# A change to a kernel

A Trainium2 kernel in Tile for eight cores. Each change is traced through the code before it is run; then its result is given, and at the end why.

## The inputs

From the reference program:

~~~python
kernel_name = 'mk_audio_tower_d1_tok_audfeat512_r4_6cce78'
~~~

The reference program's inputs, by name, type and shape, before any split over the cores:

~~~text
x: bfloat16 [64, 750, 128]
L0_tok_W: bfloat16 [128, 2048]
L0_tok_b: bfloat16 [128]
L0_attn_gamma: bfloat16 [128]
L0_attn_beta: bfloat16 [128]
L0_attn_wq1: bfloat16 [512, 128]
L0_attn_wqd: bfloat16 [512, 3]
L0_attn_wk1: bfloat16 [512, 128]
L0_attn_wkd: bfloat16 [512, 3]
L0_attn_wv1: bfloat16 [512, 128]
L0_attn_wvd: bfloat16 [512, 3]
L0_attn_wout: bfloat16 [128, 512]
L0_ffn_gate_weight: bfloat16 [16, 128]
L0_ffn_w1: bfloat16 [16, 512, 128]
L0_ffn_w2: bfloat16 [16, 128, 512]
~~~

## The kernel

This version passes the check below.

~~~python
import concourse.bass as bass
from concourse import mybir
ALU = mybir.AluOpType
ACTF = mybir.ActivationFunctionType
AX = mybir.AxisListType
BF = mybir.dt.bfloat16
F32 = mybir.dt.float32
I32 = mybir.dt.int32
U16 = mybir.dt.uint16
U32 = mybir.dt.uint32
H16 = mybir.dt.float16
AXES = ("core_a", "core_b", "hbm")
NB = 8
N = 93
G = 2
GT = 4 * N
TT = 124
NT = 6
E = 16
XW = 832
NEG = -3.0e38
def input_shard_spec():
    return {
        "x": (AXES, None, None),
        "L0_ffn_w1": (AXES, None, None),
        "L0_ffn_w2": (AXES, None, None),
    }
def bc(ap, axis, n):
    a = ap.unsqueeze(axis)
    shape = list(a.shape)
    shape[axis] = n
    return a.to_broadcast(shape)
def kernel(tc, ins, outs):
    nc = tc.nc
    x, out = ins["x"], outs[0]
    with tc.sbuf_pool(name="const", bufs=1) as C, tc.sbuf_pool(name="work", bufs=1) as S, \
            tc.psum_pool(name="ps", bufs=1) as PP:
        serial = [0]
        rot = {"A": [4, 5], "S": [0, 1, 2, 3], "O": [6, 7]}
        turn = {"A": 0, "S": 0, "O": 0}
        def bank(b, shape, dt, name):
            serial[0] += 1
            return PP.tile(shape, dt, offset=2048 * b, tag="%s_%d" % (name, serial[0]), name=name)
        def psX(x):
            def alloc(shape, dt, name):
                b = rot[x][turn[x] % len(rot[x])]
                turn[x] += 1
                return bank(b, shape, dt, name)
            return alloc
        psA, psS, psO = psX("A"), psX("S"), psX("O")
        V, A, GP, PE = nc.vector, nc.scalar, nc.gpsimd, nc.tensor
        A.preload_act_table_set("natural_log_exp_and_others")
        order = tc.manual_schedule(engines={mybir.EngineType.PE, mybir.EngineType.DVE, mybir.EngineType.Activation,
                                          mybir.EngineType.Pool})
        order.__enter__()
        Wn = S.tile([128, 2048], BF, name="Wn", tag="Wn")
        xs = S.tile([128, 8, 1024], BF, name="xs", tag="big")
        def xload(q):
            nc.sync.dma_start(
                out=xs[0:93, 2 * q:2 * q + 2, :],
                in_=x[2 * q:2 * q + 2, 0:744, :].rearrange("b (c r) d -> c b (r d)", r=8))
        wd, wn = {}, {}
        for nm in ("q", "k", "v"):
            wd[nm] = S.tile([128, 4, 3], BF, name="w%sd" % nm)
            wn[nm] = S.tile([128, 4, 128], BF, name="w%sn" % nm)
        def wload(nm):
            nc.sync.dma_start(out=wn[nm][:], in_=ins["L0_attn_w%s1" % nm].rearrange("(t p) d -> p t d", p=128))
        def wdload(nm):
            nc.sync.dma_start(out=wd[nm][:], in_=ins["L0_attn_w%sd" % nm].rearrange("(t p) j -> p t j", p=128))
        xload(0)
        nc.sync.dma_start(out=xs[93:94, :, 0:768], in_=x[:, 744:750, :].rearrange("b (o r) d -> o b (r d)", o=1))
        nc.sync.dma_start(out=Wn[:], in_=ins["L0_tok_W"][:, :])
        xload(1)
        wdload("q")
        wdload("k")
        xload(2)
        vecs = S.tile([128, 3], BF, name="vecs")
        for i, nm in enumerate(("L0_tok_b", "L0_attn_gamma", "L0_attn_beta")):
            nc.sync.dma_start(out=vecs[:, i:i + 1], in_=ins[nm].rearrange("(p o) -> p o", o=1))
        xload(3)
        wload("q")
        wload("k")
        wdload("v")
        wload("v")
        w1n = S.tile([128, 2, 4, 128], BF, name="w1n")
        nc.sync.dma_start(out=w1n[:], in_=ins["L0_ffn_w1"].rearrange("e (p q) d -> p e q d", q=4))
        w2n = S.tile([128, 2, 512], BF, name="w2n")
        nc.sync.dma_start(out=w2n[:], in_=ins["L0_ffn_w2"].rearrange("e d f -> d e f"))
        won = S.tile([128, 512], BF, name="won")
        nc.sync.dma_start(out=won[:], in_=ins["L0_attn_wout"][:, :])
        gn = S.tile([16, 128], BF, name="gn")
        nc.sync.dma_start(out=gn[:], in_=ins["L0_ffn_gate_weight"][:, :])
        warm = C.tile([128, 512], BF, name="warm")
        V.memset(warm[:], 0.0)
        ident = C.tile([128, 128], BF, name="ident")
        GP.memset(ident[:], 1.0)
        GP.affine_select(out=ident[:], in_=ident[:], compare_op=ALU.is_equal, fill=0.0, base=0,
                         pattern=[[-1, 128]], channel_multiplier=1)
        iotaj = C.tile([128, N], F32, name="iotaj")
        GP.iota(iotaj[:], [[1, N]], base=0, channel_multiplier=0, allow_small_or_imprecise_dtypes=True)
        onesd = C.tile([128, 128], BF, name="onesd")
        V.memset(onesd[:], 1.0 / 128.0)
        ones = C.tile([128, 128], BF, name="ones")
        V.memset(ones[:], 1.0)
        onesh = C.tile([128, 64], H16, name="onesh")
        V.memset(onesh[:], 1.0)
        eps2 = C.tile([128, 1], F32, name="eps2")
        V.memset(eps2[:], 1e-10)
        mhalf = C.tile([TT, 3], F32, name="mhalf")
        GP.memset(mhalf[:], -0.5)
        pTr = [S.tile([128, GT], H16, name="pT%d" % i) for i in range(8)]
        for t in pTr:
            V.memset(t[:], 0.0)
        vt = [S.tile([128, 4, 512], H16, name="v%d" % g) for g in range(G)]
        identh = C.tile([128, 128], H16, name="identh")
        V.tensor_copy(identh[:], ident[:])
        identI = C.tile([128, 144], F32, name="identI")
        identf = identI[:, 0:128]
        V.tensor_copy(identf, ident[:])
        alib = C.tile([128, 8, N], H16, name="alib")
        for h in range(8):
            V.tensor_scalar_mul(alib[:, h, :], iotaj[:], float(2.0 ** -(h + 1)))
        er = C.tile([128, 4], F32, name="er")
        V.tensor_reduce(out=er[96:128], in_=identI[96:128, 96:112].rearrange("p (c b) -> p c b", b=4), axis=AX.X, op=ALU.add)
        dr = C.tile([32, 4], F32, name="dr")
        V.tensor_reduce(out=dr[:], in_=identI[0:32, 0:16].rearrange("p (c b) -> p b c", b=4), axis=AX.X, op=ALU.add)
        V.tensor_scalar_add(dr[:], dr[:], identI[0:32, 16:17])
        w1all = S.tile([128, 8, 1024], BF, name="w1all")
        w2all = S.tile([128, 8, 1024], BF, name="w2all")
        h2s = S.tile([TT, NT, 128], BF, name="h2s")
        h2all = S.tile([TT, 8, NT * 128], BF, name="h2all")
        rts = S.tile([48, 3 * TT + 4], BF, name="rts")
        rtall = S.tile([48, 8, 3 * TT + 4], BF, name="rtall")
        ysend = S.tile([16, 128], F32, name="ysend")
        yall = S.tile([128, 128], F32, name="yall")
        WT = S.tile([128, 16, 128], BF, name="WT", tag="WT")
        xT = [S.tile([128, 4, 8, 94], BF, name="xT%d" % g, tag="xT%d" % g) for g in range(G)]
        for g in range(G):
            GP.memset(xT[g][:, :, 6:8, 93:94], 0.0)
        xnT = [S.tile([128, 4, N + 2], H16, name="xnT%d" % g) for g in range(G)]
        h0T = [S.tile([128, 4 + GT], F32, name="h0T%d" % g) for g in range(G)]
        OT = {}
        for g in range(G):
            GP.memset(xnT[g][:, :, 0:2], 0.0)
            GP.memset(h0T[g][:, GT:], 0.0)
            for hh in range(4):
                OT[g, hh] = S.tile([128, 4 + GT], H16, name="OT%d%d" % (g, hh))
        cl = C.tile([128, 8, N], H16, name="cl")
        cr = [C.tile([128, 4, N], H16, name="cr%d" % i) for i in range(2)]
        bm = C.tile([128, 8, N], BF, name="bm")
        delta = C.tile([32, 4, N], H16, name="delta")
        vecf = C.tile([128, 3], F32, name="vecf")
        wdf = S.tile([128, 4, 3], F32, name="wdf")
        def warmup(n):
            ps = psA([128, 512], F32, "ps_warm")
            for _ in range(n):
                PE.matmul(ps[:], lhsT=warm[:, 0:128], rhs=warm[:], start=True, stop=True, skip_group_check=True)
        def perm(t):
            return t[:, 0:GT].rearrange("q (i p) -> q p i", i=3)
        def tokens(ap):
            return ap.rearrange("q (p i) -> q p i", i=3)
        Wv = Wn[:].rearrange("e (d p) -> e d p", p=16)
        cpy = {"V": V.tensor_copy, "A": A.copy}
        def wtrans(half, eng):
            ps = psS([128, 8, 128], BF, "ps_W")
            for p in range(8):
                PE.transpose(ps[:, p, :], Wv[:, :, half * 8 + p], ident[:])
            cpy[eng](WT[:, half * 8:half * 8 + 8, :], ps[:])
        def xtrans(b, eng):
            t = xT[b // 4][:, b % 4]
            ps = psS([128, 8, 94], BF, "ps_x")
            for r in range(8):
                k = 94 if r < 6 else 93
                PE.transpose(ps[:, r, 0:k], xs[0:k, b, r * 128:(r + 1) * 128], ident[0:k, 0:k])
            def evac():
                cpy[eng[0]](t[:, 0:6, :], ps[:, 0:6, :])
                cpy[eng[-1]](t[:, 6:8, 0:93], ps[:, 6:8, 0:93])
            return evac
        toks = {}
        def tok(g):
            toks[g] = psO([128, 4, N], F32, "ps_tok")
            for p in range(16):
                o, r = divmod(p, 8)
                PE.matmul(toks[g][:], lhsT=WT[:, p, :], rhs=xT[g][:, :, r, o:o + N], start=(p == 0), stop=(p == 15))
        lnst = {}
        def ln1a(g, later=False):
            psf = toks[g][:].rearrange("p a b -> p (a b)")
            h0b = S.tile([128, GT], BF, name="h0b", bufs=2)
            V.tensor_scalar_add(h0b[:], psf, vecf[:, 0:1])
            A.activation(perm(h0T[g]), tokens(psf), ACTF.Identity, bias=vecf[:, 0:1])
            def mean():
                pm = (psO if g else psA)([128, GT], F32, "ps_mean")
                PE.matmul(pm[:], lhsT=onesd[:], rhs=h0b[:], start=True, stop=True)
                lnst[g] = pm
            return mean if later else mean()
        def ln1b(g):
            pm = lnst[g]
            xc = S.tile([128, GT], F32, name="xc", bufs=2)
            V.tensor_sub(tokens(xc[:]), perm(h0T[g]), tokens(pm[:]))
            sq = S.tile([128, GT], BF, name="sq", bufs=2)
            A.activation(sq[:], xc[:], ACTF.Square)
            pv = (psO if g else psA)([128, GT], F32, "ps_var")
            PE.matmul(pv[:], lhsT=onesd[:], rhs=sq[:], start=True, stop=True)
            lnst[g] = xc, pv
        def ln1c(g):
            xc, pv = lnst[g]
            lnv = S.tile([128, GT], F32, name="lnv", bufs=2)
            A.activation(lnv[:], pv[:], ACTF.Ln, bias=eps2[:], scale=1.0 + 1e-5)
            A.activation(lnv[:], lnv[:], ACTF.Exp, scale=-0.5)
            lnst[g] = xc, lnv
        def ln1d(g):
            xc, lnv = lnst[g]
            V.tensor_mul(xc[:], xc[:], lnv[:])
            V.tensor_scalar(out=xnT[g][:, :, 2:N + 2], in0=xc[:].rearrange("p (b n) -> p b n", b=4),
                            scalar1=vecf[:, 1:2], scalar2=vecf[:, 2:3], op0=ALU.mult, op1=ALU.add)
        wT = {nm: [S.tile([128, 3, 128], H16, name="w%sT%d" % (nm, t)) for t in range(4)] for nm in ("q", "k")}
        wT["v"] = S.tile([128, 3, 512], H16, name="wvT")
        dgs = {}
        dgall = S.tile([128, 12, 3, 128], BF, name="dg", tag="dg")
        def diag(nm):
            for t in range(4):
                dg = dgall[:, 4 * "qkv".index(nm) + t]
                if nm == "q":
                    for j in range(3):
                        V.tensor_scalar(out=dg[:, j, :], in0=ident[:], scalar1=wdf[:, t, j:j + 1], scalar2=None,
                                        op0=ALU.mult)
                else:
                    GP.tensor_tensor(out=dg, in0=bc(ident[:], 1, 3), in1=bc(wd[nm][:, t, :], 2, 128), op=ALU.mult)
                dgs[nm, t] = dg
        def wprep(nm, t, eng, psP):
            ps = psP([128, 3, 128], F32, "ps_w")
            PE.matmul(ps[:], lhsT=wn[nm][:, t, :], rhs=dgs[nm, t], start=True, stop=True)
            return lambda: cpy[eng](wT[nm][:, :, t * 128:(t + 1) * 128] if nm == "v" else wT[nm][t][:], ps[:])
        qT, kT = {}, {}
        def qk(g, t, engs):
            for nm, dst, eng in (("q", qT, engs[0]), ("k", kT, engs[1])):
                ps = psA([128, 4, N], F32, "ps_qk")
                for j in range(3):
                    PE.matmul(ps[:], lhsT=wT[nm][t][:, j, :], rhs=xnT[g][:, :, j:j + N], start=(j == 0), stop=(j == 2))
                d = S.tile([128, 4, N], H16, name="%sT%d%d" % (nm, g, t))
                cpy[eng](d[:], ps[:])
                dst[g, t] = d
        def vproj(g, b, eng):
            ps = psA([N, 512], F32, "ps_v")
            for j in range(3):
                PE.matmul(ps[:], lhsT=xnT[g][:, b, j:j + N], rhs=wT["v"][:, j, :], start=(j == 0), stop=(j == 2))
            cpy[eng](vt[g][0:N, b, :], ps[:])
        negs = {}
        for g in range(G):
            for hf in range(2):
                negs[g, hf] = S.tile([N, 32], H16, name="negm%d%d" % (g, hf))
                GP.memset(negs[g, hf][:], 0.0)
                GP.memset(negs[g, hf][:, 16:17], 1.0)
        def rowmax(g, hf):
            pss = [psS([N, 512], F32, "ps_s") for _ in range(4)]
            for c in range(4):
                PE.matmul(pss[c][:, 0:GT].rearrange("p (b j) -> p b j", b=4), lhsT=ident[:, 0:N],
                          rhs=bc(bm[:, 4 * hf + c, :], 1, 4), start=True, stop=False, skip_group_check=True)
            for hh in range(2):
                for b in range(4):
                    for par in range(2):
                        pb = 64 * par
                        PE.matmul(pss[2 * hh + par][:, b * N:(b + 1) * N], lhsT=qT[g, 2 * hf + hh][pb:pb + 64, b, :],
                                  rhs=kT[g, 2 * hf + hh][pb:pb + 64, b, :], start=False, stop=(b == 3),
                                  skip_group_check=True)
            for c in range(4):
                V.tensor_reduce(out=negs[g, hf][:, 4 * c:4 * c + 4],
                                in_=pss[c][:, 0:GT].rearrange("p (b j) -> p b j", b=4),
                                axis=AX.X, op=ALU.max, negate=True)
        def rowmaxT(g, hf, psP=None):
            pt = (psP or psA)([32, N], H16, "ps_nm")
            PE.transpose(pt[:], negs[g, hf][:], identh[0:N, 0:N])
            V.tensor_tensor(out=cr[hf][96:128], in0=bc(pt[:], 1, 4), in1=delta[:], op=ALU.mult)
        def scores(g, hf):
            pss = [psS([N, 512], F32, "ps_st") for _ in range(4)]
            for c in range(4):
                PE.matmul(pss[c][:, 0:GT], lhsT=cl[:, 4 * hf + c, :], rhs=cr[hf][:].rearrange("p b j -> p (b j)"),
                          start=True, stop=False, skip_group_check=True)
            for hh in range(2):
                for b in range(4):
                    for par in range(2):
                        pb = 64 * par
                        PE.matmul(pss[2 * hh + par][:, b * N:(b + 1) * N], lhsT=kT[g, 2 * hf + hh][pb:pb + 64, b, :],
                                  rhs=qT[g, 2 * hf + hh][pb:pb + 64, b, :], start=False, stop=(b == 3),
                                  skip_group_check=True)
            for c in range(4):
                A.activation(pTr[4 * hf + c][0:N], pss[c][:, 0:GT], ACTF.Exp)
        def pv(g, hh, psP):
            pu = psP([128, 512], F32, "ps_u")
            po = psP([128, 512], F32, "ps_o")
            for par in range(2):
                pb = 64 * par
                PE.matmul(pu[pb:pb + 64, 0:GT], lhsT=onesh[:, 0:64], rhs=pTr[2 * hh + par][:],
                          start=True, stop=True, skip_group_check=True)
            for b in range(4):
                for par in range(2):
                    pb = 64 * par
                    h = 2 * hh + par
                    PE.matmul(po[pb:pb + 64, b * N:(b + 1) * N], lhsT=vt[g][:, b, h * 64:h * 64 + 64],
                              rhs=pTr[2 * hh + par][:, b * N:(b + 1) * N], start=True, stop=True,
                              skip_group_check=True)
            rec = S.tile([128, GT], F32, name="rec", bufs=3)
            A.activation(rec[:], pu[:, 0:GT], ACTF.Ln)
            A.activation(rec[:], rec[:], ACTF.Exp, scale=-1.0)
            return lambda: V.tensor_mul(perm(OT[g, hh]), tokens(po[:, 0:GT]), tokens(rec[:]))
        iota16 = C.tile([128, E], F32, name="iota16")
        xn2 = {}
        oh = S.tile([TT, 2, NT, E], F32, name="oh")
        M = [S.tile([TT, 3, E + 1], BF, name="M%d" % g) for g in range(G)]
        dl = S.tile([TT, NT], F32, name="dl")
        v8 = S.tile([TT, NT, 8], F32, name="v8")
        i8 = S.tile([TT, NT, 8], U32, name="i8")
        wog = S.tile([128, 4, 144], H16, name="wog")
        wlo = S.tile([128, 4, 16], H16, name="wlo")
        hps, rsts = {}, {}
        def begin(g, b):
            hps[g] = bank(b, [128, 3, 144], F32, "ps_h1")
            for i in range(3):
                PE.matmul(hps[g][:, i, :], lhsT=h0T[g][:, TT * i:TT * i + 128], rhs=identI[:], start=(i == 0), stop=False,
                          skip_group_check=True)
        def accum(g, t):
            for i in range(3):
                w = OT[g, t][:, TT * i:TT * i + 128]
                PE.matmul(hps[g][:, i, :], lhsT=w, rhs=wog[:, t, :], start=False, stop=False, skip_group_check=True)
                PE.matmul(hps[g][:, i, 128:144], lhsT=w, rhs=wlo[:, t, :], start=False, stop=(t == 3), skip_group_check=True)
        def gate(g):
            ks = slice(3 * g, 3 * g + 3)
            for i in range(3):
                V.max(v8[:, 3 * g + i, :], hps[g][0:TT, i, 128:144])
            for i in range(3):
                V.max_index(i8[:, 3 * g + i, :], v8[:, 3 * g + i, :], hps[g][0:TT, i, 128:144])
            V.tensor_tensor(out=oh[:, :, ks, :], in0=bc(bc(iota16[0:TT, :], 1, 3), 1, 2),
                            in1=bc(i8[:, ks, 0:2].rearrange("p k a -> p a k"), 3, E), op=ALU.is_equal)
            V.tensor_tensor(out=M[g][:, :, 1:E + 1], in0=oh[:, 0, ks, :], in1=oh[:, 1, ks, :], op=ALU.add)
        def ln2stats(g):
            st = S.tile([TT, 3, 6], F32, name="st", bufs=2)
            mv = S.tile([TT, 3, 2], F32, name="mv", bufs=2)
            for i in range(3):
                V.bn_stats(st[:, i, :], hps[g][0:TT, i, 0:128])
            return st, mv
        def ln2aggr(g, stmv):
            st, mv = stmv
            for i in range(3):
                V.bn_aggr(mv[:, i, :], st[:, i, :])
            rst = S.tile([TT, 3], F32, name="rst", bufs=2)
            GP.tensor_scalar_add(rst[:], mv[:, :, 1], 1e-5)
            GP.tensor_tensor(out=rst[:], in0=rst[:], in1=mhalf[:], op=ALU.pow)
            rsts[g] = mv, rst
        def ln2(g):
            ks = slice(3 * g, 3 * g + 3)
            mv, rst = rsts[g]
            nmr = S.tile([TT, 3], F32, name="nmr", bufs=2)
            GP.tensor_tensor(out=nmr[:], in0=mv[:, :, 0], in1=rst[:], op=ALU.mult)
            GP.tensor_scalar_mul(nmr[:], nmr[:], -1.0)
            for i in range(3):
                t = S.tile([TT, 128], H16, name="xn2_%d" % (3 * g + i))
                A.activation(t[:], hps[g][0:TT, i, 0:128], ACTF.Identity, bias=nmr[:, i:i + 1], scale=rst[:, i:i + 1])
                xn2[3 * g + i] = t
        def route(g):
            ks = slice(3 * g, 3 * g + 3)
            GP.tensor_tensor(out=dl[:, ks], in0=v8[:, ks, 0], in1=v8[:, ks, 1], op=ALU.subtract)
            GP.tensor_tensor(out=dl[:, ks], in0=dl[:, ks], in1=rsts[g][1][:], op=ALU.mult)
        GP.affine_select(out=bm[:], in_=alib[:], compare_op=ALU.is_ge, fill=NEG, base=0,
                         pattern=[[0, 8], [-1, N]], channel_multiplier=1)
        for t in cr:
            GP.memset(t[:], 0.0)
            GP.affine_select(out=t[:], in_=t[:], compare_op=ALU.is_ge, fill=-60000.0, base=0,
                             pattern=[[0, 4], [1, N]], channel_multiplier=-1)
        diag("k")
        GP.memset(vt[0][:], 0.0)
        diag("v")
        GP.memset(vt[1][:], 0.0)
        xg, win, indB, indS, offs, hot = {}, {}, {}, {}, {}, {}
        CH = ((0, 512), (512, 256))
        why = "a count of experts that end at or before the block, clamped to 0..15; a slot number, 0..744"
        for g in range(G):
            xg[g] = S.tile([128, XW], H16, name="xg%d" % g)
            GP.memset(xg[g][:, 768:XW], 0.0)
        def posmm(g, b):
            pp = bank(b, [128, 68], F32, "ps_pos")
            cum = pp[0:TT, 17:68]
            for k in range(3):
                PE.matmul(pp[:, 0:17], lhsT=ones[0:TT, :], rhs=M[g][:, k, :], start=(k == 0), stop=(k == 2),
                          skip_group_check=True)
            PE.matmul(cum, lhsT=Utri[0:TT, 0:TT], rhs=M[g][:].rearrange("p k e -> p (k e)"), start=False, stop=False,
                      skip_group_check=True)
            for k, q in ((1, 0), (2, 0), (2, 1)):
                PE.matmul(cum[:, 17 * k:17 * k + 17], lhsT=ones[0:TT, 0:TT], rhs=M[g][:, q, :], start=False,
                          stop=(q == 1), skip_group_check=True)
            return pp
        pk = {}
        def pos(g, pp):
            off = S.tile([128, 17], F32, name="off%d" % g)
            V.tensor_tensor_scan(out=off[:], data0=onesf[:], data1=pp[:, 0:17], initial=0.0, op0=ALU.mult, op1=ALU.add)
            offs[g] = off
            ps = S.tile([TT, 3, E], F32, name="pos%d" % g)
            V.tensor_tensor(out=ps[:], in0=pp[0:TT, 17:68].rearrange("p (k e) -> p k e", k=3)[:, :, 1:17],
                            in1=bc(off[0:TT, 0:16], 1, 3), op=ALU.add)
            tmp = S.tile([TT, 2, 3, E], F32, name="tmp%d" % g)
            V.tensor_tensor(out=tmp[:], in0=oh[:, :, 3 * g:3 * g + 3, :], in1=bc(ps[:], 1, 2), op=ALU.mult)
            pk[g] = S.tile([TT, 2, 3], F32, name="pk%d" % g)
            V.tensor_reduce(out=pk[g][:], in_=tmp[:], axis=AX.X, op=ALU.add)
        def blocks(g):
            le = S.tile([1, 11, E], F32, name="le%d" % g)
            V.tensor_tensor(out=le[:], in0=bc(offs[g][0:1, 1:17], 1, 11), in1=bc(blk[0:1, 1:12], 2, E), op=ALU.is_le)
            ebf = S.tile([1, 11], F32, name="ebf%d" % g)
            V.tensor_reduce(out=ebf[:], in_=le[:], axis=AX.X, op=ALU.add)
            eb = S.tile([1, 11], I32, name="eb%d" % g)
            V.tensor_scalar_min(eb[:], ebf[:], 15.0)
            offi = S.tile([1, E], I32, name="offi%d" % g)
            V.tensor_copy(offi[:], offs[g][0:1, 0:16])
            return eb, offi
        def inds(g):
            off, end = offs[g][:, 0:16], offs[g][:, 1:17]
            c1 = S.tile([128, 6, E], F32, name="c1", bufs=2)
            GP.tensor_tensor(out=c1[:], in0=bc(slt[:], 2, E), in1=bc(off, 1, 6), op=ALU.subtract)
            GP.tensor_single_scalar(c1[:], c1[:], 64.0, op=ALU.is_ge)
            c2 = S.tile([128, 6, E], F32, name="c2", bufs=2)
            GP.tensor_tensor(out=c2[:], in0=bc(end, 1, 6), in1=bc(slt[:], 2, E), op=ALU.subtract)
            GP.tensor_single_scalar(c2[:], c2[:], 0.0, op=ALU.is_gt)
            indB[g] = S.tile([128, 6, E], BF, name="indB%d" % g)
            GP.tensor_tensor(out=indB[g][:], in0=c1[:], in1=c2[:], op=ALU.mult)
            c3 = S.tile([128, E], F32, name="c3", bufs=2)
            GP.tensor_tensor(out=c3[:], in0=end, in1=off, op=ALU.subtract)
            GP.tensor_scalar(out=c3[:], in0=c3[:], scalar1=row64[:, 0:1], scalar2=None, op0=ALU.is_gt)
            indS[g] = S.tile([128, 8, E], BF, name="indS%d" % g)
            GP.tensor_tensor(out=indS[g][:], in0=pat[:], in1=bc(c3[:], 1, 8), op=ALU.mult)
        ENG = {"V": mybir.EngineType.DVE, "G": mybir.EngineType.Pool}
        engs = {"V": V, "G": GP}
        def regload(ap, n, top):
            return nc.values_load_multi_w_load_instructions(ap, engines=(ENG[n],), min_val=0, max_val=top,
                                                            skip_runtime_bounds_check_because=why)[1]
        wb = {}
        def weights(g, eb, lo=0, hi=11):
            if not wb:
                wb[0] = wb[1] = S.tile([128, 11, 512], BF, name="wb", tag="dg")
            r = regload(eb[0:1, lo:hi], "G", 15)
            for i in range(lo, hi):
                GP.tensor_copy(wb[g][:, i, :].bitcast(F32), w1f[:, bass.ds(r[i - lo], 1), :].bitcast(F32))
        def windows(g, offi, n, lo, hi):
            r = regload(offi[0:1, lo:hi], n, 744)
            for e in range(lo, hi):
                engs[n].tensor_copy(win[g][:, e, :], xg[g][:, bass.ds(r[e - lo], 64)])
        def onehots(g, c):
            lo, w = CH[c]
            if not hot:
                hot["big"] = S.tile([128, 2, 6, 512], H16, name="onehot", tag="big")
            big = hot["big"][:, (2 * g + c) % 2]
            for k in range(3):
                for a in range(2):
                    V.tensor_scalar(out=big[0:TT, 2 * k + a, 0:w], in0=iotaS[0:TT, lo:lo + w],
                                    scalar1=pk[g][:, a, k:k + 1], scalar2=None, op0=ALU.is_equal)
            hot[g, c] = big
        def gather(g, c, b):
            lo, w = CH[c]
            pg = bank(b, [128, 512], F32, "ps_xg")
            for k in range(3):
                for a in range(2):
                    PE.matmul(pg[:, 0:w], lhsT=xn2[3 * g + k][:], rhs=hot[g, c][0:TT, 2 * k + a, 0:w],
                              start=(k == 0 and a == 0), stop=(k == 2 and a == 1))
            def evac(eng):
                cpy[eng](xg[g][:, lo:lo + w], pg[:, 0:w])
            return evac
        w1f = w1all[:].rearrange("p r (e f) -> p (r e) f", e=2)
        def base(g, P, b):
            ps = bank(b, [128, 2, 512], F32, "ps_h")
            hb = S.tile([128, 2, 512], BF, name="hb", bufs=4)
            for u in range(2):
                for hf in range(2):
                    B = 4 * P + 2 * u + hf
                    PE.matmul(ps[64 * hf:64 * hf + 64, u, :], lhsT=xg[g][:, 64 * B:64 * B + 64],
                              rhs=wb[g][:, max(B - 1, 0), :], start=True, stop=True, skip_group_check=True)
            A.activation(hb[:], ps[:], ACTF.Silu)
            return [(hb[:, u, :], indB[g][:, 2 * P + u, :]) for u in range(2)]
        def starts(g, P, b):
            ps = bank(b, [128, 2, 512], F32, "ps_h")
            hb = S.tile([128, 2, 512], BF, name="hb", bufs=4)
            for u in range(2):
                for hf in range(2):
                    e = 4 * P + 2 * u + hf
                    PE.matmul(ps[64 * hf:64 * hf + 64, u, :], lhsT=win[g][:, e, :], rhs=w1f[:, e, :], start=True, stop=True,
                              skip_group_check=True)
            A.activation(hb[:], ps[:], ACTF.Silu)
            return [(hb[:, u, :], indS[g][:, 2 * P + u, :]) for u in range(2)]
        first = [True]
        def hsum(parts, last=False):
            for u, (hb, ind) in enumerate(parts):
                for q in range(4):
                    PE.matmul(phs[:, q, :], lhsT=hb[:, q * 128:(q + 1) * 128], rhs=ind,
                              start=first[0], stop=(last and u == 1), skip_group_check=True)
                    first[0] = False
        warmup(6)
        e0 = xtrans(0, "V")
        e1 = xtrans(1, "A")
        e0(); e1()
        wtrans(0, "V")
        wtrans(1, "A")
        e2 = xtrans(2, "V")
        e3 = xtrans(3, "VA")
        e2(); e3()
        V.tensor_scalar_mul(wdf[:], wd["q"][:], 0.125)
        V.tensor_copy(vecf[:], vecs[:])
        diag("q")
        tok(0)
        e4 = xtrans(4, "V")
        e5 = xtrans(5, "A")
        ln1a(0)
        e4(); e5()
        e6 = xtrans(6, "V")
        e7 = xtrans(7, "V")
        ln1b(0)
        e6()
        wq = [wprep("q", t, "VA"[t % 2], psO if t < 1 else psS) for t in range(4)]
        e7()
        ln1c(0)
        wq[0](); wq[1]()
        wk = [wprep("k", t, "AV"[t % 2], psS) for t in range(2)]
        ln1d(0)
        wq[2](); wq[3]()
        wk[0](); wk[1]()
        wk = [wprep("k", t, "AV"[t % 2], psS) for t in range(2, 4)]
        tok(1)
        wk[0](); wk[1]()
        wins = S.tile([128, G, E, 64], H16, name="win", tag="WT")
        for g in range(G):
            win[g] = wins[:, g]
        mean = ln1a(1, True)
        qk(0, 0, "VA")
        mean()
        qk(0, 1, "VA")
        ln1b(1)
        V.tensor_copy(delta[:], bc(dr[:], 2, N))
        V.tensor_scalar_mul(cl[0:96], bc(ident[0:96, 0:N], 1, 8), 1024.0)
        ln1c(1)
        ln1d(1)
        rowmax(0, 0)
        wv = [wprep("v", t, "A", psO) for t in range(2)]
        for w in wv:
            w()
        wv = [wprep("v", t, "A", psO) for t in range(2, 4)]
        for w in wv:
            w()
        qk(0, 2, "AA")
        qk(0, 3, "AA")
        rowmaxT(0, 0)
        for a in range(2):
            V.scalar_tensor_tensor(out=cl[96:128, 4 * a:4 * a + 4, :], in0=alib[96:128, 4 * a:4 * a + 4, :],
                                   scalar=identI[96:128, 112:113], in1=bc(er[96:128], 2, N),
                                   op0=ALU.mult, op1=ALU.add)
        pw1 = psO([128, 8, 128], BF, "ps_w1")
        for e in range(2):
            for q in range(4):
                PE.transpose(pw1[:, e * 4 + q, :], w1n[:, e, q, :], ident[:])
        rowmax(0, 1)
        pw2 = psO([128, 8, 128], BF, "ps_w2")
        w2v = w2n[:].rearrange("d e (p q) -> d e p q", q=4)
        for e in range(2):
            for q in range(4):
                PE.transpose(pw2[:, e * 4 + q, :], w2v[:, e, :, q], ident[:])
        w12 = S.tile([128, 2048], BF, name="w12", tag="xT0")
        w1s, w2s = w12[:, 0:1024], w12[:, 1024:2048]
        A.copy(w1s, pw1[:].rearrange("p a b -> p (a b)"))
        vproj(0, 0, "A")
        vproj(0, 1, "A")
        scores(0, 0)
        V.tensor_copy(w2s, pw2[:].rearrange("p a b -> p (a b)"))
        col = tc.collective(replica_groups=[list(range(8))], sems=6,
                            shared_outs=[w1all[:], w2all[:], h2all[:], rtall[:], yall[:]])
        cc = col.__enter__()
        s1, s2, s3, s4, s5, s6 = cc.sems
        n1 = cc.remote_dma_broadcast_einops(w1all[:], w1s, remote_sem=s1, repeat="R p f -> S p R f")
        n2 = cc.remote_dma_broadcast_einops(w2all[:], w2s, remote_sem=s2, repeat="R p f -> S p R f")
        cc.wait_inc(s1, n1, acquire=[w1all[:]])
        cc.wait_inc(s2, n2, acquire=[w2all[:]])
        rowmaxT(0, 1)
        vproj(0, 2, "V")
        vproj(0, 3, "V")
        qk(1, 0, "VA")
        scores(0, 1)
        o = pv(0, 0, psO)
        qk(1, 1, "VV")
        o()
        rowmax(1, 0)
        pwo = psA([128, 4, 128], BF, "ps_wo")
        for t in range(4):
            PE.transpose(pwo[:, t, :], won[:, t * 128:(t + 1) * 128], ident[:])
        gT = S.tile([128, 16], BF, name="gT")
        pgt = psA([128, 16], BF, "ps_g")
        PE.transpose(pgt[:], gn[:], ident[0:16, 0:16])
        V.tensor_copy(wog[:, :, 0:128], pwo[:])
        V.tensor_copy(gT[:], pgt[:])
        wonf = S.tile([128, 512], F32, name="wonf", tag="Wn")
        GP.tensor_copy(wonf[:], won[:])
        o = pv(0, 1, psO)
        qk(1, 2, "AA")
        o()
        qk(1, 3, "AV")
        o = pv(0, 2, psO)
        rowmaxT(1, 0)
        pgm = psA([128, 16], F32, "ps_gm")
        PE.matmul(pgm[:], lhsT=onesd[:], rhs=gT[:], start=True, stop=True)
        V.tensor_tensor(out=identI[:, 128:144], in0=gT[:], in1=pgm[:], op=ALU.subtract)
        rowmax(1, 1)
        o()
        pw = psA([128, 4, 16], F32, "ps_wg")
        for t in range(4):
            PE.matmul(pw[:, t, :], lhsT=wonf[:, t * 128:(t + 1) * 128], rhs=identI[:, 128:144], start=(t == 0), stop=True,
                      skip_group_check=True)
        V.tensor_copy(wog[:, :, 128:144], pw[:])
        V.tensor_tensor(out=wlo[:], in0=pw[:], in1=wog[:, :, 128:144], op=ALU.subtract)
        o = pv(0, 3, psO)
        vproj(1, 0, "A")
        scores(1, 0)
        o()
        rowmaxT(1, 1)
        vproj(1, 1, "V")
        vproj(1, 2, "V")
        scores(1, 1)
        vproj(1, 3, "V")
        for g in range(G):
            GP.memset(M[g][:], 0.0)
            for hh in range(4):
                GP.memset(OT[g, hh][:, GT:], 0.0)
        GP.iota(iota16[:], [[1, E]], base=0, channel_multiplier=0, allow_small_or_imprecise_dtypes=True)
        Utri = C.tile([128, 128], BF, name="Utri")
        GP.affine_select(out=Utri[:], in_=ones[:], compare_op=ALU.is_gt, fill=0.0, base=0,
                         pattern=[[1, 128]], channel_multiplier=-1)
        onesf = C.tile([128, 17], F32, name="onesf")
        GP.memset(onesf[:], 1.0)
        iotaS = C.tile([128, 768], U16, name="iotaS")
        GP.iota(iotaS[:], [[1, 768]], base=0, channel_multiplier=0)
        blk = C.tile([1, 12], F32, name="blk")
        GP.iota(blk[:], [[64, 12]], base=0, channel_multiplier=0, allow_small_or_imprecise_dtypes=True)
        slt = C.tile([128, 6], F32, name="slt")
        GP.iota(slt[:], [[128, 6]], base=0, channel_multiplier=1, allow_small_or_imprecise_dtypes=True)
        row64 = C.tile([128, 1], F32, name="row64")
        pat = C.tile([128, 8, E], F32, name="pat")
        GP.memset(pat[:], 1.0)
        for hf in range(2):
            r = slice(64 * hf, 64 * hf + 64)
            GP.iota(row64[r, :], [[0, 1]], base=0, channel_multiplier=1, allow_small_or_imprecise_dtypes=True)
            GP.affine_select(out=pat[r], in_=pat[r], compare_op=ALU.is_equal, fill=0.0, base=hf,
                             pattern=[[2, 8], [-1, E]], channel_multiplier=0)
        GP.memset(rts[:], 0.0)
        rot["A"] = [5]
        begin(0, 4)
        for t in range(4):
            accum(0, t)
        o = pv(1, 0, psO)
        gate(0)
        o()
        pp = posmm(0, 5)
        o = pv(1, 1, psO)
        sm = ln2stats(0)
        ln2aggr(0, sm)
        pos(0, pp)
        o()
        ln2(0)
        eb0, offi0 = blocks(0)
        weights(0, eb0)
        begin(1, 3)
        accum(1, 0)
        o = pv(1, 2, psO)
        onehots(0, 0)
        A.copy(h2s[:, 0:3, :], hps[0][0:TT, :, 0:128])
        accum(1, 1)
        o()
        ev = gather(0, 0, 5)
        onehots(0, 1)
        o = pv(1, 3, psO)
        ev("A")
        accum(1, 2)
        inds(0)
        ev = gather(0, 1, 2)
        o()
        A.preload_act_table_set("silu_and_others")
        accum(1, 3)
        ev("A")
        gate(1)
        pb = [base(0, 0, 0), base(0, 1, 4)]
        windows(0, offi0, "G", 0, 8)
        pp = posmm(1, 7)
        sm = ln2stats(1)
        ln2aggr(1, sm)
        pos(1, pp)
        phs = bank(6, [128, 4, E], F32, "ps_hs")
        ln2(1)
        windows(0, offi0, "G", 8, 16)
        onehots(1, 0)
        eb1, offi1 = blocks(1)
        weights(1, eb1, 0, 11)
        pb.append(base(0, 2, 0))
        hsum(pb.pop(0))
        pb.append(starts(0, 0, 4))
        hsum(pb.pop(0))
        onehots(1, 1)
        ev = gather(1, 0, 2)
        pb.append(starts(0, 1, 0))
        hsum(pb.pop(0))
        ev("V")
        V.tensor_copy(h2s[:, 3:6, :], hps[1][0:TT, :, 0:128])
        n3 = cc.remote_dma_broadcast_einops(h2all[:], h2s[:].rearrange("p a b -> p (a b)"), remote_sem=s3,
                                            repeat="R p f -> S p R f")
        cc.wait_inc(s3, n3, acquire=[h2all[:]])
        inds(1)
        ev = gather(1, 1, 7)
        pb.append(starts(0, 2, 4))
        hsum(pb.pop(0))
        ev("V")
        windows(1, offi1, "V", 0, 16)
        route(0)
        route(1)
        pb.append(starts(0, 3, 0))
        hsum(pb.pop(0))
        rw = S.tile([TT, 2, NT], F32, name="rw")
        th = S.tile([TT, NT], F32, name="th")
        A.activation(th[:], dl[:], ACTF.Tanh, scale=0.5)
        GP.tensor_scalar(out=rw[:, 0, :], in0=th[:], scalar1=0.5, scalar2=0.5, op0=ALU.mult, op1=ALU.add)
        GP.tensor_scalar(out=rw[:, 1, :], in0=th[:], scalar1=-0.5, scalar2=0.5, op0=ALU.mult, op1=ALU.add)
        R = S.tile([TT, NT, E], BF, name="R")
        r1 = S.tile([TT, 2, NT, E], F32, name="r1")
        GP.tensor_tensor(out=r1[:], in0=oh[:], in1=bc(rw[:], 3, E), op=ALU.mult)
        GP.tensor_tensor(out=R[:], in0=r1[:, 0], in1=r1[:, 1], op=ALU.add)
        sele = C.tile([128, 48], F32, name="sele")
        V.memset(sele[:], 0.0)
        for c in range(2):
            V.tensor_reduce(out=sele[:, 32 * c:32 * c + 16], in_=identf.rearrange("p (r e) -> p e r", r=8),
                            axis=AX.X, op=ALU.add)
        hs = S.tile([128, 4, E], BF, name="hs")
        w2f = w2all[:].rearrange("p r (e q d) -> p (r e) q d", e=2, q=4)
        py = None
        def ypart(P):
            V.tensor_copy(hs[:, :, 4 * P:4 * P + 4], phs[:, :, 4 * P:4 * P + 4])
            for e in range(4 * P, 4 * P + 4):
                for q in range(4):
                    PE.matmul(py[:, e:e + 1], lhsT=w2f[:, e, q, :], rhs=hs[:, q, e:e + 1], start=(q == 0), stop=(q == 3),
                              skip_group_check=True)
        seq = [(base, 0), (base, 1), (base, 2), (starts, 0), (starts, 1), (starts, 2), (starts, 3)]
        for n, (f, P) in enumerate(seq):
            pb.append(f(1, P, (2, 4, 0)[n % 3]))
            hsum(pb.pop(0))
            if n == 0:
                pcnt = bank(7, [48, 1], F32, "ps_cnt")
                for hf in range(2):
                    for g in range(G):
                        for k in range(3):
                            PE.matmul(pcnt[32 * hf:32 * hf + 16], lhsT=M[g][:, k, 1:17], rhs=ones[0:TT, 0:1],
                                      start=(g == 0 and k == 0), stop=(g == 1 and k == 2), skip_group_check=True)
                    V.tensor_copy(rts[32 * hf:32 * hf + 16, 3 * TT:3 * TT + 2].bitcast(F32), pcnt[32 * hf:32 * hf + 16])
            if n == 2:
                pr = bank(7, [48, 3, TT], BF, "ps_rt")
                for k in range(NT):
                    g, i = divmod(k, 3)
                    PE.transpose(pr[32 * g:32 * g + 16, i, :], R[:, k, :], ident[0:TT, 0:TT])
                for g in range(2):
                    V.tensor_copy(rts[32 * g:32 * g + 16, 0:3 * TT], pr[32 * g:32 * g + 16].rearrange("p k t -> p (k t)"))
                n4 = cc.remote_dma_broadcast_einops(rtall[:], rts[:], remote_sem=s4, repeat="R p f -> S p R f")
                cc.wait_inc(s4, n4, acquire=[rtall[:]])
            if n == 5:
                py = bank(7, [128, E], F32, "ps_y")
                ypart(0)
        ypart(1)
        hsum(pb.pop(0))
        ypart(2)
        hsum(pb.pop(0), last=True)
        ypart(3)
        ysb = S.tile([128, E], F32, name="ysb")
        V.tensor_copy(ysb[:], py[:])
        pyt = bank(6, [16, 128], F32, "ps_yt")
        PE.transpose(pyt[:], ysb[:], identf)
        V.tensor_copy(ysend[:], pyt[:])
        n5 = cc.remote_dma_broadcast_einops(yall[:], ysend[:], remote_sem=s5, repeat="R p f -> S (R p) f")
        cc.wait_inc(s5, n5, acquire=[yall[:]])
        col.__exit__(None, None, None)
        cnt = S.tile([48, 1], F32, name="cnt")
        V.memset(cnt[:], 1.0)
        for c in range(2):
            r = slice(32 * c, 32 * c + 16)
            V.tensor_reduce(out=cnt[r], in_=rtall[r, :, 3 * TT:3 * TT + 2].bitcast(F32).rearrange("p r o -> p o r"),
                            axis=AX.X, op=ALU.add)
        V.tensor_scalar_max(cnt[:], cnt[:], 1.0)
        V.reciprocal(cnt[:], cnt[:])
        fbank = [0, 1, 2, 3, 4]
        def prefill(r):
            ps = bank(fbank[r % 5], [TT, 3, 128], F32, "ps_f0")
            PE.matmul(ps[:].rearrange("p a b -> p (a b)"), lhsT=ident[0:TT, 0:TT],
                      rhs=h2all[:, r, 0:384], start=True, stop=False, skip_group_check=True)
            return ps
        pre = {r: prefill(r) for r in range(5)}
        pym = bank(5, [48, 128], F32, "ps_ym")
        PE.matmul(pym[:], lhsT=sele[:], rhs=yall[:], start=True, stop=True)
        ym = S.tile([48, 128], BF, name="ym")
        V.tensor_scalar_mul(ym[:], pym[:], cnt[:, 0:1])
        ov = out.rearrange("(r g b) n d -> r g (b n) d", r=8, g=2)
        osb8 = S.tile([TT, 8, 2, 384], BF, name="osb", tag="big")
        for r in range(8):
            p0 = pre[r]
            p1 = bank((6, 7, 5)[r % 3], [TT, 3, 128], F32, "ps_f1")
            for i in range(3):
                PE.matmul(p0[:, i, :], lhsT=rtall[0:16, r, i * TT:(i + 1) * TT], rhs=ym[0:16, :], start=False,
                          stop=(i == 2), skip_group_check=True)
                PE.matmul(p1[:, i, :], lhsT=rtall[32:48, r, i * TT:(i + 1) * TT], rhs=ym[32:48, :], start=(i == 0),
                          stop=(i == 2), skip_group_check=True)
            osb = osb8[:, r]
            A.copy(osb[:, 0, :], p0[:].rearrange("p a b -> p (a b)"))
            V.tensor_tensor(out=osb[:, 1, :], in0=p1[:].rearrange("p a b -> p (a b)"), in1=h2all[:, r, 384:768],
                            op=ALU.add)
            nc.sync.dma_start(out=ov[r].rearrange("g (p i) d -> p g (i d)", i=3), in_=osb)
            if 1 <= r < 4:
                pre[r + 4] = prefill(r + 4)
        order.__exit__(None, None, None)
~~~

## The check

Each version is built for the chip and then run in the instruction-level simulator with its race detector on. The run must end, and the outputs must be finite and agree with the reference within bounds. A version can fail by a data race, a semaphore race, a deadlock, NaN or inf, wrong values, a read of memory that it has not written, or a refusal by the build. The simulator fills memory that was never written with NaN and refuses most reads of bytes that still belong to an earlier tile. Tile gives a tile its slot at its first write; tiles of one tag take their slots in the order in which the code first writes them, while other ready work may be reordered; a deadlock over slots is found when the kernel is built.

## Change 1, to the kernel above

~~~diff
--- before.py
+++ after.py
@@ -514,21 +514,59 @@
         e7()
         ln1c(0)
         wq[0](); wq[1]()
-        wk = [wprep("k", t, "AV"[t % 2], psS) for t in range(2)]
+        wk = [wprep("k", t, "AV"[t % 2], (psS, psA, psA, psS)[t]) for t in range(3)]
         ln1d(0)
         wq[2](); wq[3]()
-        wk[0](); wk[1]()
-        wk = [wprep("k", t, "AV"[t % 2], psS) for t in range(2, 4)]
+        wk[0](); wk[1](); wk[2]()
+        wk = wprep("k", 3, "V", psS)
         tok(1)
-        wk[0](); wk[1]()
+        wk()
         wins = S.tile([128, G, E, 64], H16, name="win", tag="WT")
         for g in range(G):
             win[g] = wins[:, g]
+        for g in range(G):
+            GP.memset(M[g][:], 0.0)
+            for hh in range(4):
+                GP.memset(OT[g, hh][:, GT:], 0.0)
+        GP.iota(iota16[:], [[1, E]], base=0, channel_multiplier=0, allow_small_or_imprecise_dtypes=True)
+        Utri = C.tile([128, 128], BF, name="Utri")
+        GP.affine_select(out=Utri[:], in_=ones[:], compare_op=ALU.is_gt, fill=0.0, base=0,
+                         pattern=[[1, 128]], channel_multiplier=-1)
+        onesf = C.tile([128, 17], F32, name="onesf")
+        GP.memset(onesf[:], 1.0)
+        iotaS = C.tile([128, 768], U16, name="iotaS")
+        GP.iota(iotaS[:], [[1, 768]], base=0, channel_multiplier=0)
+        blk = C.tile([1, 12], F32, name="blk")
+        GP.iota(blk[:], [[64, 12]], base=0, channel_multiplier=0, allow_small_or_imprecise_dtypes=True)
+        slt = C.tile([128, 6], F32, name="slt")
+        GP.iota(slt[:], [[128, 6]], base=0, channel_multiplier=1, allow_small_or_imprecise_dtypes=True)
+        row64 = C.tile([128, 1], F32, name="row64")
+        pat = C.tile([128, 8, E], F32, name="pat")
+        GP.memset(pat[:], 1.0)
+        for hf in range(2):
+            r = slice(64 * hf, 64 * hf + 64)
+            GP.iota(row64[r, :], [[0, 1]], base=0, channel_multiplier=1, allow_small_or_imprecise_dtypes=True)
+            GP.affine_select(out=pat[r], in_=pat[r], compare_op=ALU.is_equal, fill=0.0, base=hf,
+                             pattern=[[2, 8], [-1, E]], channel_multiplier=0)
+        GP.memset(rts[:], 0.0)
         mean = ln1a(1, True)
         qk(0, 0, "VA")
         mean()
         qk(0, 1, "VA")
         ln1b(1)
+        pwo = psS([128, 4, 128], BF, "ps_wo")
+        for t in range(4):
+            PE.transpose(pwo[:, t, :], won[:, t * 128:(t + 1) * 128], ident[:])
+        gT = S.tile([128, 16], BF, name="gT")
+        pgt = psS([128, 16], BF, "ps_g")
+        PE.transpose(pgt[:], gn[:], ident[0:16, 0:16])
+        V.tensor_copy(gT[:], pgt[:])
+        pgm = psS([128, 16], F32, "ps_gm")
+        PE.matmul(pgm[:], lhsT=onesd[:], rhs=gT[:], start=True, stop=True)
+        V.tensor_copy(wog[:, :, 0:128], pwo[:])
+        wonf = S.tile([128, 512], F32, name="wonf", tag="Wn")
+        GP.tensor_copy(wonf[:], won[:])
+        V.tensor_tensor(out=identI[:, 128:144], in0=gT[:], in1=pgm[:], op=ALU.subtract)
         V.tensor_copy(delta[:], bc(dr[:], 2, N))
         V.tensor_scalar_mul(cl[0:96], bc(ident[0:96, 0:N], 1, 8), 1024.0)
         ln1c(1)
@@ -541,6 +579,12 @@
         for w in wv:
             w()
         qk(0, 2, "AA")
+        pw = psO([128, 4, 16], F32, "ps_wg")
+        for t in range(4):
+            PE.matmul(pw[:, t, :], lhsT=wonf[:, t * 128:(t + 1) * 128], rhs=identI[:, 128:144], start=(t == 0), stop=True,
+                      skip_group_check=True)
+        V.tensor_copy(wog[:, :, 128:144], pw[:])
+        V.tensor_tensor(out=wlo[:], in0=pw[:], in1=wog[:, :, 128:144], op=ALU.subtract)
         qk(0, 3, "AA")
         rowmaxT(0, 0)
         for a in range(2):
@@ -581,91 +625,47 @@
         qk(1, 1, "VV")
         o()
         rowmax(1, 0)
-        pwo = psA([128, 4, 128], BF, "ps_wo")
-        for t in range(4):
-            PE.transpose(pwo[:, t, :], won[:, t * 128:(t + 1) * 128], ident[:])
-        gT = S.tile([128, 16], BF, name="gT")
-        pgt = psA([128, 16], BF, "ps_g")
-        PE.transpose(pgt[:], gn[:], ident[0:16, 0:16])
-        V.tensor_copy(wog[:, :, 0:128], pwo[:])
-        V.tensor_copy(gT[:], pgt[:])
-        wonf = S.tile([128, 512], F32, name="wonf", tag="Wn")
-        GP.tensor_copy(wonf[:], won[:])
         o = pv(0, 1, psO)
         qk(1, 2, "AA")
         o()
         qk(1, 3, "AV")
         o = pv(0, 2, psO)
         rowmaxT(1, 0)
-        pgm = psA([128, 16], F32, "ps_gm")
-        PE.matmul(pgm[:], lhsT=onesd[:], rhs=gT[:], start=True, stop=True)
-        V.tensor_tensor(out=identI[:, 128:144], in0=gT[:], in1=pgm[:], op=ALU.subtract)
+        o()
         rowmax(1, 1)
-        o()
-        pw = psA([128, 4, 16], F32, "ps_wg")
-        for t in range(4):
-            PE.matmul(pw[:, t, :], lhsT=wonf[:, t * 128:(t + 1) * 128], rhs=identI[:, 128:144], start=(t == 0), stop=True,
-                      skip_group_check=True)
-        V.tensor_copy(wog[:, :, 128:144], pw[:])
-        V.tensor_tensor(out=wlo[:], in0=pw[:], in1=wog[:, :, 128:144], op=ALU.subtract)
         o = pv(0, 3, psO)
         vproj(1, 0, "A")
         scores(1, 0)
         o()
         rowmaxT(1, 1)
         vproj(1, 1, "V")
-        vproj(1, 2, "V")
-        scores(1, 1)
-        vproj(1, 3, "V")
-        for g in range(G):
-            GP.memset(M[g][:], 0.0)
-            for hh in range(4):
-                GP.memset(OT[g, hh][:, GT:], 0.0)
-        GP.iota(iota16[:], [[1, E]], base=0, channel_multiplier=0, allow_small_or_imprecise_dtypes=True)
-        Utri = C.tile([128, 128], BF, name="Utri")
-        GP.affine_select(out=Utri[:], in_=ones[:], compare_op=ALU.is_gt, fill=0.0, base=0,
-                         pattern=[[1, 128]], channel_multiplier=-1)
-        onesf = C.tile([128, 17], F32, name="onesf")
-        GP.memset(onesf[:], 1.0)
-        iotaS = C.tile([128, 768], U16, name="iotaS")
-        GP.iota(iotaS[:], [[1, 768]], base=0, channel_multiplier=0)
-        blk = C.tile([1, 12], F32, name="blk")
-        GP.iota(blk[:], [[64, 12]], base=0, channel_multiplier=0, allow_small_or_imprecise_dtypes=True)
-        slt = C.tile([128, 6], F32, name="slt")
-        GP.iota(slt[:], [[128, 6]], base=0, channel_multiplier=1, allow_small_or_imprecise_dtypes=True)
-        row64 = C.tile([128, 1], F32, name="row64")
-        pat = C.tile([128, 8, E], F32, name="pat")
-        GP.memset(pat[:], 1.0)
-        for hf in range(2):
-            r = slice(64 * hf, 64 * hf + 64)
-            GP.iota(row64[r, :], [[0, 1]], base=0, channel_multiplier=1, allow_small_or_imprecise_dtypes=True)
-            GP.affine_select(out=pat[r], in_=pat[r], compare_op=ALU.is_equal, fill=0.0, base=hf,
-                             pattern=[[2, 8], [-1, E]], channel_multiplier=0)
-        GP.memset(rts[:], 0.0)
         rot["A"] = [5]
         begin(0, 4)
         for t in range(4):
             accum(0, t)
+        vproj(1, 2, "V")
+        scores(1, 1)
+        vproj(1, 3, "A")
+        gate(0)
         o = pv(1, 0, psO)
-        gate(0)
+        sm = ln2stats(0)
+        ln2aggr(0, sm)
         o()
         pp = posmm(0, 5)
         o = pv(1, 1, psO)
-        sm = ln2stats(0)
-        ln2aggr(0, sm)
+        ln2(0)
         pos(0, pp)
-        o()
-        ln2(0)
         eb0, offi0 = blocks(0)
         weights(0, eb0)
+        o()
+        onehots(0, 0)
         begin(1, 3)
         accum(1, 0)
         o = pv(1, 2, psO)
-        onehots(0, 0)
         A.copy(h2s[:, 0:3, :], hps[0][0:TT, :, 0:128])
         accum(1, 1)
+        ev = gather(0, 0, 5)
         o()
-        ev = gather(0, 0, 5)
         onehots(0, 1)
         o = pv(1, 3, psO)
         ev("A")
@@ -688,8 +688,8 @@
         windows(0, offi0, "G", 8, 16)
         onehots(1, 0)
         eb1, offi1 = blocks(1)
+        pb.append(base(0, 2, 0))
         weights(1, eb1, 0, 11)
-        pb.append(base(0, 2, 0))
         hsum(pb.pop(0))
         pb.append(starts(0, 0, 4))
         hsum(pb.pop(0))
~~~

### Trace

1. Hunks in order.
 - a: `wk` becomes three preps on `(psS, psA, psA)`, then `wprep("k", 3, "V", psS)`.
 - b: the Pool constants (`M`, `OT` tails, `iota16`, `Utri`, `onesf`, `iotaS`, `blk`, `slt`, `row64`, `pat`, `rts`) move up, to before `ln1a(1, True)`.
 - c: `pwo`, `gT`, `pgt`, `pgm`, `wonf` and `identI[:, 128:144]` move up after `ln1b(1)`, on `psS`.
 - d: `pw`, `wog[:, :, 128:144]` and `wlo` move between `qk(0, 2)` and `qk(0, 3)`, on `psO`.
 - e: the old copies go, and `o()` comes before `rowmax(1, 1)`.
 - f: `rot["A"] = [5]`, `begin(0, 4)` and the four `accum(0, t)` rise above `vproj(1, 2)`, `scores(1, 1)` and `vproj(1, 3, "A")`.
 - g: `gate(0)`, `ln2stats`, `ln2`, `o()`, `onehots(0, 0)` and `gather(0, 0, 5)` are re-placed.
 - h: `base(0, 2, 0)` moves before `weights(1, eb1, 0, 11)`.

2. Hunk a, banks. S turns: `xtrans` 0 and 1 take banks 0, 1; `wtrans` 2, 3; `xtrans` 2 to 7 take 0, 1, 2, 3, 0, 1. `wq` t=0 takes bank 7 from `psO`, t=1..3 take 2, 3, 0. A turns: warmup 4, `ps_mean` 5, `ps_var` 4. So `wk` t=0 is bank 1, t=1 bank 5, t=2 bank 4, t=3 bank 2. Can one of these wait for a reader written later? Bank 1 held `ps_x` 7, read by `e7()`. Bank 5 held the mean, read in `ln1b(0)`. Bank 4 held the variance, read by the `Ln` in `ln1c(0)`. Bank 2 held `wq[1]`, evacuated just above. Every releasing read stands earlier in the code. The evacuation engines stay A, V, A, V, and all four `wT["k"]` are filled before `qk(0, 0)`.

3. Hunk b, names. `M`, `OT`, `rts`, `iota16` and `ones` exist already; `Utri`, `onesf`, `blk` and the rest are closure variables assigned before `posmm`, `pos`, `blocks`, `inds` and `onehots` are called. Does a moved memset now erase data? `GP.memset(M[g][:], 0.0)` comes ahead of the `gate` write of columns 1..16. `GP.memset(OT[g, hh][:, GT:], 0.0)` touches columns 372..375 while `perm(OT)` writes 0..371, so they are disjoint. `rts` is filled much later. The memsets precede all data writes.

4. Hunk c, banks. The next S turns are 15, 16, 17: `pwo` bank 3, `pgt` bank 0, `pgm` bank 1. Bank 3 last held `wq[2]`, bank 0 `wq[3]`, bank 1 `wk[0]`, all evacuated before `tok(1)`. The following `rowmax(0, 0)` takes 2, 3, 0, 1, and the reads of `pwo`, `pgt` and `pgm` on Vector are written before it. The chain Vector `gT` copy, TensorE `pgm`, Vector subtraction is in code order on both queues, so there is no cycle.

5. Hunk c, SBUF. `wonf` has tag "Wn"; is `Wn` still read? `Wv` is read only in `wtrans`, both calls long before. `won` and `gn` come from DMAs issued in the opening. Writing `identI[:, 128:144]` early: `dr` reads columns 0..16, `er` 96..111, the `cl` scalar column 112, `identf` 0..127. None meets 128..143. `pw` and `begin` read those columns after the write.

6. Operand rules for the moved lines. `GP.tensor_copy(wonf[:], won[:])` is SBUF to SBUF, which suits GpSimd having no PSUM access. The Vector subtraction takes `gT` from SBUF and `pgm` from PSUM; `wlo` takes `pw` from PSUM and `wog` from SBUF. The Trainium skill's PSUM page allows at most one PSUM tensor input for a VectorE instruction, and each has one.

7. Hunk d. O turns: `tok(0)` 6, `wq` 7, `tok(1)` 6, mean 7, variance 6, `wv` 7, 6, 7, 6, then `pw` 7, `pw1` 6, `pw2` 7. Bank 7's `wv[2]` is evacuated by its `w()` before `pw`; bank 6's `wv[3]` likewise before `pw1`; `pw` is read by Vector before `pw2`. The flags `start=(t == 0)` on disjoint 16-column ranges: the first matmul clears the bank's bits, the later three overwrite where clear, as the skill's PSUM page describes. `pv(0, 0)` then takes 6 and 7, after `A.copy(w1s)` and the `w2s` copy. Removing four A turns and adding two leaves the A parity unchanged.

8. Hunks e and f. Does `accum(0, t)` meet unwritten `OT[0, 3]`? Its `o()` follows `scores(1, 0)`, before `begin(0, 4)`. The last slice is 248..375, covered by data plus the memset tail. `wog` and `wlo` are complete from hunk d. Bank 4's last A tile has its evacuation written already. With `rot["A"] = [5]`, `vproj(1, 2)` and `vproj(1, 3)` both take bank 5 in turn, the Vector copy lying between; bank 4 is left to `hps[0]`. `scores(1, 1)` rewrites `pTr[4..7]` after `pv(0, 2)` and `pv(0, 3)` read them.

9. Hunk f continued: `pv(1, 0)` reads every `vt[1]` b; `vproj(1, 0)` to `vproj(1, 3)` all stand above it. `posmm(0, 5)` waits on ScalarE's read of `vproj(1, 3)`, earlier, and on `M[0]` from `gate(0)`, earlier.

10. Hunk g. `pv` reuses banks 6 and 7 each time, and it is enough that each `o()` precedes the next `pv`. Order: `pv(1, 0)`, `o()`, `posmm`, `pv(1, 1)`, ..., `weights`, `o()`, `onehots`, `begin(1, 3)`, `accum(1, 0)`, `pv(1, 2)`, `accum(1, 1)`, `gather`, `o()`, `onehots(0, 1)`, `pv(1, 3)`. Each pair is kept, and `accum(1, 1)` follows the write of `OT[1, 1]`, `accum(1, 2)` that of `OT[1, 2]`. `begin(1, 3)` needs bank 3 from `scores(1, 1)`, whose `Exp` reads are earlier. `gather(0, 0, 5)` needs bank 5 from `posmm`, read by `pos(0, pp)`, and `xn2[0..2]` from `ln2(0)`: both earlier. `ln2(0)` on ScalarE waits for GpSimd's `nmr`, whose inputs come from `ln2aggr(0)`.

11. Hunk h. `wb[0] = wb[1]` is one tile. `base(0, 2, 0)` reads blocks 7..10 for group 0; `weights(1)` now writes after it, so group 0's weights are read. Banks 0 and 1 held `base(0, 0, 0)`, whose Silu is earlier. GpSimd waits on TensorE, which needs `xg[0]` and the old `wb`, both from earlier code: no cycle. Group 1's `base` still follows `weights(1)`. The order is if anything safer.

12. Weighing. No access lacks its writer, no bank waits on later code, and no space is added. The riskiest new access is `begin(0, 4)` with `accum(0, 3)` ahead of `scores(1, 1)`, closed by the `o()` after `scores(1, 0)` and by `rot["A"] = [5]` before the later `vproj` calls. The expectation is that the check is met.

Verdict before the run: it passes the check (chance of passing: 88 in 100).

### Result

The version passed the check.

## Why change 1 passed

A near version read memory that it had not written, or went out of bounds:

~~~text
concourse.bass_interp.WorkerFailure: Worker process crashed during simulation: 1 (exit code 1), 2 (exit code 1), 3 (exit code 1), 4 (exit code 1), 5 (exit code 1), 6 (exit code 1), 7 (exit code 1), 8 (exit code 1)
Worker 1 raised RuntimeError: Attempt to read data for sbuf tensor OT00_210 (id: 57) accessed memory that's partially uninitialized
(The other workers' errors are in this exception's `raised`, and on stderr.)
~~~

From that version to this one:

~~~diff
--- before.py
+++ after.py
@@ -525,4 +525,29 @@
         for g in range(G):
             win[g] = wins[:, g]
+        for g in range(G):
+            GP.memset(M[g][:], 0.0)
+            for hh in range(4):
+                GP.memset(OT[g, hh][:, GT:], 0.0)
+        GP.iota(iota16[:], [[1, E]], base=0, channel_multiplier=0, allow_small_or_imprecise_dtypes=True)
+        Utri = C.tile([128, 128], BF, name="Utri")
+        GP.affine_select(out=Utri[:], in_=ones[:], compare_op=ALU.is_gt, fill=0.0, base=0,
+                         pattern=[[1, 128]], channel_multiplier=-1)
+        onesf = C.tile([128, 17], F32, name="onesf")
+        GP.memset(onesf[:], 1.0)
+        iotaS = C.tile([128, 768], U16, name="iotaS")
+        GP.iota(iotaS[:], [[1, 768]], base=0, channel_multiplier=0)
+        blk = C.tile([1, 12], F32, name="blk")
+        GP.iota(blk[:], [[64, 12]], base=0, channel_multiplier=0, allow_small_or_imprecise_dtypes=True)
+        slt = C.tile([128, 6], F32, name="slt")
+        GP.iota(slt[:], [[128, 6]], base=0, channel_multiplier=1, allow_small_or_imprecise_dtypes=True)
+        row64 = C.tile([128, 1], F32, name="row64")
+        pat = C.tile([128, 8, E], F32, name="pat")
+        GP.memset(pat[:], 1.0)
+        for hf in range(2):
+            r = slice(64 * hf, 64 * hf + 64)
+            GP.iota(row64[r, :], [[0, 1]], base=0, channel_multiplier=1, allow_small_or_imprecise_dtypes=True)
+            GP.affine_select(out=pat[r], in_=pat[r], compare_op=ALU.is_equal, fill=0.0, base=hf,
+                             pattern=[[2, 8], [-1, E]], channel_multiplier=0)
+        GP.memset(rts[:], 0.0)
         mean = ln1a(1, True)
         qk(0, 0, "VA")
@@ -622,29 +647,4 @@
         scores(1, 1)
         vproj(1, 3, "A")
-        for g in range(G):
-            GP.memset(M[g][:], 0.0)
-            for hh in range(4):
-                GP.memset(OT[g, hh][:, GT:], 0.0)
-        GP.iota(iota16[:], [[1, E]], base=0, channel_multiplier=0, allow_small_or_imprecise_dtypes=True)
-        Utri = C.tile([128, 128], BF, name="Utri")
-        GP.affine_select(out=Utri[:], in_=ones[:], compare_op=ALU.is_gt, fill=0.0, base=0,
-                         pattern=[[1, 128]], channel_multiplier=-1)
-        onesf = C.tile([128, 17], F32, name="onesf")
-        GP.memset(onesf[:], 1.0)
-        iotaS = C.tile([128, 768], U16, name="iotaS")
-        GP.iota(iotaS[:], [[1, 768]], base=0, channel_multiplier=0)
-        blk = C.tile([1, 12], F32, name="blk")
-        GP.iota(blk[:], [[64, 12]], base=0, channel_multiplier=0, allow_small_or_imprecise_dtypes=True)
-        slt = C.tile([128, 6], F32, name="slt")
-        GP.iota(slt[:], [[128, 6]], base=0, channel_multiplier=1, allow_small_or_imprecise_dtypes=True)
-        row64 = C.tile([128, 1], F32, name="row64")
-        pat = C.tile([128, 8, E], F32, name="pat")
-        GP.memset(pat[:], 1.0)
-        for hf in range(2):
-            r = slice(64 * hf, 64 * hf + 64)
-            GP.iota(row64[r, :], [[0, 1]], base=0, channel_multiplier=1, allow_small_or_imprecise_dtypes=True)
-            GP.affine_select(out=pat[r], in_=pat[r], compare_op=ALU.is_equal, fill=0.0, base=hf,
-                             pattern=[[2, 8], [-1, E]], channel_multiplier=0)
-        GP.memset(rts[:], 0.0)
         gate(0)
         o = pv(1, 0, psO)
~~~

The change could most easily have broken at `accum(0, t)`, which now runs before `scores(1, 1)`. For i = 2 it reads `OT[g, t][:, TT * i:TT * i + 128]`, columns 248 to 375. The lazily called `V.tensor_mul(perm(OT[g, hh]), ...)` writes only columns 0 to 371, because `GT` is 4 * 93 = 372. Columns 372 to 375 come from `GP.memset(OT[g, hh][:, GT:], 0.0)` alone.

In this version that memset is written right after the `win[g] = wins[:, g]` loop, well ahead of `begin(0, 4)`, so Tile has an earlier write on which to order the matmul.

The near version left the Pool block after `vproj(1, 3, "A")`, that is, after `accum(0, t)`. Tile tracks dependencies in code order, so no write of the tail preceded the read. Its message names `OT00_210` as "partially uninitialized": the tile for g = 0, hh = 0, with data in 372 columns and nothing in the last four. The reading matmul is not named; it is likely the i = 2 slice of `accum(0, 0)`. The rule comes from the check: a version can fail by a read of memory that it has not written.

The other half of the data is closed by the `o()` after `scores(1, 0)`, which writes `OT[0, 3]` before `begin(0, 4)`.

The trace in hindsight. The forecast was right. Step 8 decided it: "The last slice is 248..375, covered by data plus the memset tail." Step 3 supplies the place of the memset and its columns 372..375. The near run confirms that this is the line that matters.

Step 12 holds in "no space is added": the moved lines declare the same SBUF tiles as before, and `wonf` keeps the tag "Wn"; only their place in the code changes. Recounted, the S turns 15, 16, 17 give banks 3, 0, 1, and the O turns put `pw` on bank 7, as stated. 

The result settles the doubts over bank reuse in steps 2, 4, 7 and 10 for the simulator only; the chip was not run.

To carry over. When accumulating matmuls are moved earlier, check that every byte of their operand slices, padding columns included, has a writer earlier in the code; a memset of the tail that would otherwise come after the reader has to move with it.
